# A change to a kernel

A Trainium2 kernel in raw Bass. Each change is traced through the code before it is run; then its result is given, and at the end why.

## The inputs

From the reference program:

~~~python
kernel_name = 'mk_recurrent_d1_jaxref_r8_341a5f'
_drawn_inputs = setup_inputs
def setup_inputs(seed: int=0):
    np.random.seed(seed)
    _w = jnp.asarray
    def _L0_attn_setup():
        import jax, jax.numpy as jnp
        import numpy as np
        import math
        B, S, DM = (1, 256, 512)
        H, HKV, HD = (32, 8, 128)
        EPS = 1e-06
        NEG_INF = -1e+30
        def _alibi_slopes(n_heads: int) -> np.ndarray:
            start = 2 ** (-2 ** (-(math.log2(n_heads) - 3)))
            return np.array([start * start ** i for i in range(n_heads)], dtype=np.float32)
        def _rmsnorm(t, w):
            tf = t.astype(jnp.float32)
            inv = jax.lax.rsqrt(jnp.mean(tf * tf, axis=-1, keepdims=True) + EPS)
            return (tf * inv * w).astype(t.dtype)
        key = jax.random.key(seed)
        ks = jax.random.split(key, 5)
        std = 0.02
        return {'x': jax.random.normal(ks[0], (B, S, DM), dtype=jnp.float32), 'Wq': jax.random.normal(ks[1], (H * HD, DM), dtype=jnp.float32) * std, 'Wk': jax.random.normal(ks[2], (HKV * HD, DM), dtype=jnp.float32) * std, 'Wv': jax.random.normal(ks[3], (HKV * HD, DM), dtype=jnp.float32) * std, 'Wo': jax.random.normal(ks[4], (H * HD, DM), dtype=jnp.float32).T * (std / math.sqrt(2 * 32)), 'q_norm_w': jnp.ones((HD,), dtype=jnp.float32), 'k_norm_w': jnp.ones((HD,), dtype=jnp.float32)}
    _L0_attn_in = _L0_attn_setup()
    def _L0_ffn_setup():
        import jax, jax.numpy as jnp
        import numpy as np
        B, S, H, I = (4, 256, 512, 1376)
        key = jax.random.key(seed)
        k0, k1, k2, k3 = jax.random.split(key, 4)
        scale = 0.02
        return {'x': jax.random.normal(k0, (B, S, H), dtype=jnp.float32), 'w_gate': jax.random.normal(k1, (I, H), dtype=jnp.float32) * scale, 'w_up': jax.random.normal(k2, (I, H), dtype=jnp.float32) * scale, 'w_down': jax.random.normal(k3, (H, I), dtype=jnp.float32) * scale}
    _L0_ffn_in = _L0_ffn_setup()
    _d = {'L0_attn_x': _L0_attn_in['x'], 'L0_attn_Wq': _L0_attn_in['Wq'], 'L0_attn_Wk': _L0_attn_in['Wk'], 'L0_attn_Wv': _L0_attn_in['Wv'], 'L0_attn_Wo': _L0_attn_in['Wo'], 'L0_attn_q_norm_w': _L0_attn_in['q_norm_w'], 'L0_attn_k_norm_w': _L0_attn_in['k_norm_w'], 'L0_ffn_w_gate': _L0_ffn_in['w_gate'], 'L0_ffn_w_up': _L0_ffn_in['w_up'], 'L0_ffn_w_down': _L0_ffn_in['w_down']}
    _x0 = _d['L0_attn_x']
    _d['L0_attn_x'] = jax.random.normal(jax.random.fold_in(jax.random.key(seed), 1), (2, 1024, 512), dtype=_x0.dtype)
    del _x0
    return _d
def setup_inputs(seed=0):
    import zlib
    import numpy as np
    out = dict(_drawn_inputs(seed))
    spreads = {'L0_attn_q_norm_w': (1.0, 0.6), 'L0_attn_k_norm_w': (1.0, 0.6)}
    factors = {'L0_attn_Wq': 8.0,
     'L0_attn_Wk': 8.0,
     'L0_attn_Wv': 8.0,
     'L0_attn_Wo': 8.0,
     'L0_ffn_w_gate': 8.0,
     'L0_ffn_w_up': 8.0,
     'L0_ffn_w_down': 8.0}
    for name, (base, spread) in spreads.items():
        noise = np.random.default_rng([zlib.crc32(name.encode()), seed]).standard_normal(out[name].shape)
        drawn = base * np.exp(spread * noise) if base else spread * noise
        out[name] = jnp.asarray(drawn.astype(out[name].dtype))
    for name, factor in factors.items():
        out[name] = (out[name] * factor).astype(out[name].dtype)
    return out
~~~

## The kernel

This version passes the check below. Parts that the changes do not touch are left out, as marked.

~~~python
from contextlib import ExitStack
import numpy as np
import concourse.bass as bass
from concourse import mybir
F32 = mybir.dt.float32
F32R = mybir.dt.float32r
I32 = mybir.dt.int32
ALU = mybir.AluOpType
ACT = mybir.ActivationFunctionType
AX = mybir.AxisListType
P = 128
B, S, D = 2, 1024, 512
TILES = S // P
DC = D // P
H, HKV = 32, 8
G = H // HKV
UNITS = HKV
INNER = 1376
# ... lines 19 to 25 stand in the diff
NW = D + KV
NGU = 2 * DC * P
NCH = NGU + D
NQK = (G + 1) * P
VBUFS = 4
GATES = 3
MASK = 2.0 ** 110
# ... lines 33 to 38 stand in the diff
TURNS = TILES * (TILES + 1) // 2
BEFORE = [TILES] + list(range(1, TILES))
RING_PER_STEP = 2
TURN_AT = [sum(BEFORE[1:i + 1]) - BEFORE[i] for i in range(TILES)] + [TURNS - TILES]
RBANKS = 3
RING = TURNS + RING_PER_STEP * TILES
RING_AT = [RING_PER_STEP - TILES]
# ... lines 46 to 53 left out
def ring_bank(r):
    return RING_BANK[r % RING]
# ... lines 56 to 61 left out
def build(nc, x, w_qkv, w_o, w_ffn, q_norm, k_norm, rel, slopes, inv_slopes, ident_in, out):
    ctx = ExitStack()
    with ctx:
        def sb(name, shape, dt=F32):
            return ctx.enter_context(nc.sbuf_tensor(name, shape, dt))
        def psum(name, shape):
            return ctx.enter_context(nc.psum_tensor(name, shape, F32))
        def sem(name):
            return ctx.enter_context(nc.semaphore(name))
        xT_hi, xT_lo = sb("xT_hi", [P, DC, S], F32R), sb("xT_lo", [P, DC, S], F32R)
        y = sb("y", [P, TILES, D])
        qkv_raw, o_raw = sb("qkv_raw", [P, DC, NW]), sb("o_raw", [P, G * D])
# ... lines 74 to 79 left out
        probs = [sb("probs0", [P, G, S - P]), sb("probs1", [P, G, S])]
# ... lines 81 to 85 left out
        v_nat = sb("v_nat", [P, VBUFS, P])
        rel_sb, ident = sb("rel_sb", [P, S]), sb("ident", [P, P])
        slope, inv_slope = sb("slope", [P, G]), sb("inv_slope", [P, G + 1])
        norm_w, wcol = sb("norm_w", [P, 2]), sb("wcol", [P, 1])
# ... lines 90 to 95 stand in the diff
        f_raw = [w_raw[:, k * NCH:(k + 1) * NCH] for k in range(2)]
        gu_hi, gu_lo = [[w[:, k * NGU:(k + 1) * NGU] for k in range(2)] for w in (kv_hi, kv_lo)]
        d_hi, d_lo = [[w[:, k, :] for k in range(2)] for w in (qT_hi, qT_lo)]
        probs0 = probs[0][:, :, :].rearrange("p g n -> p (g n)")
# ... lines 100 to 103 left out
        xn = probs[1][:, :, :].rearrange("p g n -> p (g n)").rearrange("p (t d) -> p t d", d=D)
        qkv_ps = psum("qkv_ps", [P, 2 * BANK])
        score_ps = psum("score_ps", [P, 2, BANK])
        ring_ps = psum("ring_ps", [P, RBANKS, BANK])
        out_ps = psum("out_ps", [P, BANK])
# ... lines 109 to 119 stand in the diff
        stats_done, mv_done = sem("stats_done"), sem("mv_done")
        xn_done, xT_turned, xT_high, xT_low = sem("xn_done"), sem("xT_turned"), sem("xT_high"), sem("xT_low")
        y_free, y_zero = sem("y_free"), sem("y_zero")
        w_high, w_split, o_high = sem("w_high"), sem("w_split"), sem("o_high")
        o_split = sem("o_split")
        projected, squared, summed, rq_done = sem("projected"), sem("squared"), sem("summed"), sem("rq_done")
        qk_done, v_staged, v_high, v_split = sem("qk_done"), sem("v_staged"), sem("v_high"), sem("v_split")
        scored, biased, exped = sem("scored"), sem("biased"), sem("exped")
        ring_full, ring_high, ring_lowd = sem("ring_full"), sem("ring_high"), sem("ring_lowd")
# ... lines 129 to 134 stand in the diff
        f_gu_done, f_silu_done, f_prod_done = sem("f_gu_done"), sem("f_silu_done"), sem("f_prod_done")
        f_high, f_low, f_down = sem("f_high"), sem("f_low"), sem("f_down")
        gate_done, gated, out_ready, stored = sem("gate_done"), sem("gated"), sem("out_ready"), sem("stored")
        wcol_done = sem("wcol_done")
        sp_passed = sem("sp_passed")
        block = ctx.enter_context(nc.Block())
        def units(b, body):
            for g in range(UNITS):
                body(b * UNITS + g, g == 0, g == UNITS - 1)
        def feed(body):
# ... lines 145 to 150 stand in the diff
        def _(sp):
            def alone(sem, value):
                sp.wait_ge(sem, value)
                sp.sem_inc(sp_passed, 1)
            def load_unit(g):
                sp.dma_start(qkv_raw[:, :, :].rearrange("p c n -> p (c n)"),
                             w_qkv[bass.ds(g, 1), :, :].rearrange("a p n -> p (a n)")).then_inc(qkv_in, 16)
            def load_o(g):
                sp.dma_start(o_raw[:, :], w_o[bass.ds(g, 1), :, :].rearrange("a p n -> p (a n)")).then_inc(o_in, 16)
            def load_inv(g):
                sp.dma_start(inv_slope[:, :], inv_slopes[bass.ds(g, 1), :, :].rearrange("a p n -> p (a n)")).then_inc(inv_in, 16)
            def load_slope(g):
                sp.dma_start(slope[:, :], slopes[bass.ds(g, 1), :, :].rearrange("a p n -> p (a n)")).then_inc(slope_in, 16)
# ... lines 164 to 176 stand in the diff
            sp.sem_inc(y_free, 1)
            for b in range(B):
                for g in range(UNITS - 1):
                    U = b * UNITS + g
                    alone(w_split, (U + 1) * DC)
# ... lines 182 to 226 left out
        def _(pe):
# ... lines 228 to 231 left out
            def project(U, i, acc, early):
                if not early:
                    pe.wait_ge(qk_done, tile(U, i) - 1)
                    pe.wait_ge(v_staged, tile(U, i) - 1)
                for c in range(DC):
                    if i == 0:
                        pe.wait_ge(w_split, U * DC + c + 1)
                    for xT, w in ((xT_hi, qkv_hi), (xT_hi, qkv_lo), (xT_lo, qkv_hi)):
                        a = xT[:, c, i * P:(i + 1) * P]
                        go, end = c == 0 and xT is xT_hi and w is qkv_hi, c == DC - 1 and xT is xT_lo
                        pe.matmul(acc[:, 0:BANK], a, w[:, c, 0:D], start=go, stop=end)
                        mm = pe.matmul(acc[:, BANK:BANK + KV], a, w[:, c, D:NW], start=go, stop=end)
                mm.then_inc(projected, 1)
            def turn_q(U, i, r, first, t):
                ring_free(U, r, first)
                pe.wait_ge(qk_done, t)
                for h in range(G):
                    tr = pe.transpose(ring_ps[:, ring_bank(r), h * P:(h + 1) * P], qk[i % 2][:, h * P:(h + 1) * P], ident[:, :])
                tr.then_inc(ring_full, 1)
            def turn_k(U, i, r, first):
                ring_free(U, r, first)
                pe.transpose(ring_ps[:, ring_bank(r), 0:P], qk[i % 2][:, G * P:NQK], ident[:, :]).then_inc(ring_full, 1)
            def scores(U, i, k, first):
                n = SCORE_AT[i] + k
                h, part = k // HEAD_CHUNKS[i], k % HEAD_CHUNKS[i]
                lo, hi = part * BANK, min((part + 1) * BANK, (i + 1) * P)
                if k == 0:
                    low = 1 if first and i == 0 else RING_AT[i] - 1
                    pe.wait_ge(ring_lowd, U * RING + low + 1)
# ... lines 261 to 267 stand in the diff
                r, p = RING_AT[i] + j, (i - 1) % TILES
                ring_free(U, r, first)
                for h in range(G):
                    if j == 0:
                        pe.wait_ge(divided, (U * TILES + i - 1) * G + h + 1)
                    tr = pe.transpose(ring_ps[:, ring_bank(r), h * P:(h + 1) * P],
                                      probs[p % 2][:, h, j * P:(j + 1) * P], ident[:, :])
                tr.then_inc(ring_full, 1)
            def weigh(U, i, j, turns, first):
# ... lines 277 to 282 left out
                for v, pt in ((v_hi, pT_hi), (v_hi, pT_lo), (v_lo, pT_hi)):
                    mm = pe.matmul(out_ps[:, :], v[:, j * P:(j + 1) * P], pt[:, slot, :],
# ... lines 285 to 287 left out
            def out_project(U, i, heads=range(G)):
                if heads[0] == 0:
                    pe.wait_ge(att_split, U * TILES + i - 1)
                for h in heads:
                    if i == 2 and h % 2 == 0:
                        pe.wait_ge(o_split, 2 * U + h // 2 + 1)
                    for a, w in ((attT_hi, o_hi), (attT_hi, o_lo), (attT_lo, o_hi)):
                        mm = pe.matmul(out_ps[:, :], a[:, h * P:(h + 1) * P], w[:, h * D:(h + 1) * D],
                                       start=(h == 0 and a is attT_hi and w is o_hi),
                                       stop=(h == G - 1 and a is attT_lo))
                if heads[-1] == G - 1:
                    mm.then_inc(out_proj, 1)
# ... lines 300 to 309 stand in the diff
                    return
                if first and i == 1:
                    pe.wait_ge(qk_done, tile(U, 2))
                    pe.wait_ge(v_staged, tile(U, 2))
                elif not (last and i >= TILES - 2):
# ... lines 315 to 324 left out
                for k in range(slots):
# ... lines 326 to 335 left out
                    if ahead and turns and k == turns + 1:
                        turn_q(U, (i + 1) % TILES, RING_AT[i] + BEFORE[i], first, tile(U, i + 1))
                        turn_k(U, (i + 1) % TILES, RING_AT[i] + BEFORE[i] + 1, first)
                    if 0 <= k - LAG < turns:
                        weigh(U, i, k - LAG, turns, first)
# ... lines 341 to 350 stand in the diff
                    n = b * CHUNKS + c
                    pe.wait_ge(f_gu_split, n + 1)
                    if c not in (0, 1):
                        pe.wait_ge(f_prod_done, n - 1)
                    for part, acc in ((0, gate_ps[k]), (1, up_ps[k])):
                        for d in range(DC):
                            for w, xT in ((gu_hi, xT_hi), (gu_hi, xT_lo), (gu_lo, xT_hi)):
                                at = (part * DC + d) * P
                                mm = pe.matmul(acc, w[k][:, at:at + P], xT[:, d, half * BANK:(half + 1) * BANK],
# ... lines 360 to 362 left out
                def down(c, k):
# ... lines 364 to 370 left out
                    for t in range(HT):
                        for a, w in ((pT_hi, d_hi), (pT_hi, d_lo), (pT_lo, d_hi)):
                            mm = pe.matmul(down_ps[t], a[:, k, t * P:(t + 1) * P], w[k],
# ... lines 374 to 376 left out
                def chunk(c, k, half):
# ... lines 378 to 381 left out
                    if c == CHUNKS - 1:
                        if b + 1 < B:
                            pe.wait_ge(f_prod_done, (b + 1) * CHUNKS)
                            for t in range(HT):
                                turn_x(b + 1, t)
                        down(c, k)
                def unit(U, first, last):
# ... lines 389 to 398 stand in the diff
                    for i in range(TILES + 2 if last else TILES):
                        if i == TILES + 1:
                            gate_up(0, 0, 0)
                        step(U, i, first, last)
# ... lines 403 to 405 left out
        def _(act):
            def square(acc, t, first):
                act.wait_ge(projected, t)
                if not first:
                    act.wait_ge(summed, t - 1)
                act.activation(qk_sq, acc[:, 0:(G + 1) * P], ACT.Square).then_inc(squared, 1)
            def stage_v(acc, i, t, early):
                if not early:
                    act.wait_ge(v_split, t - VBUFS)
                act.activation(v_nat[:, i % VBUFS, :], acc[:, BANK + P:BANK + KV], ACT.Copy).then_inc(v_staged, 1)
            def high_q(U, i, r):
                act.wait_ge(ring_full, U * RING + r + 1)
                act.activation(qT_hi[:, i % 2, :], ring_ps[:, ring_bank(r), :],
                               ACT.Copy, scale=wcol[:, 0:1]).then_inc(ring_high, 1)
            def high_k(U, i, r):
                act.wait_ge(ring_full, U * RING + r + 1)
                act.activation(kT_hi[:, i * P:(i + 1) * P], ring_ps[:, ring_bank(r), 0:P], ACT.Copy).then_inc(ring_high, 1)
            def exp(U, i, h):
                act.wait_ge(biased, U * SCORES + SCORE_AT[i] + (h + 1) * HEAD_CHUNKS[i])
                row = probs[i % 2][:, h, 0:(i + 1) * P]
                act.activation(row, row, ACT.Exp, scale=-1.0, bias=low_min[:, i % 2, h, HEAD_CHUNKS[i] - 1:HEAD_CHUNKS[i]],
                               accum_out=row_sum[:, i % 2, h:h + 1]).then_inc(exped, 1)
            def high_probs(U, i, j, first):
# ... lines 429 to 432 left out
                act.activation(pT_hi[:, n % SLOTS, :], ring_ps[:, ring_bank(r), :], ACT.Copy).then_inc(ring_high, 1)
            def high_att(U, i):
                act.wait_ge(weighed, U * TURNS + (TURN_AT[i] if i <= TILES else TURNS))
                act.activation(attT_hi[:, :], out_ps[:, :], ACT.Copy).then_inc(att_high, 1)
            def high_o(U, part, used):
                if part == 0:
                    act.wait_ge(o_in, (U + 1) * 16)
                    if used:
                        act.wait_ge(out_proj, U * TILES)
# ... lines 442 to 457 stand in the diff
                    act.wait_ge(f_in[k], (b * (CHUNKS // 2) + c // 2 + 1) * 16)
                    if c == 0:
                        act.wait_ge(biased, (b + 1) * UNITS * SCORES)
                    elif c == 1:
                        act.wait_ge(weighed, (b + 1) * UNITS * TURNS)
                    else:
                        act.wait_ge(f_gu_done, n - 1)
                    act.activation(gu_hi[k], f_raw[k][:, 0:NGU], ACT.Copy).then_inc(f_gu_high, 1)
                def high_down(c, k):
                    n = b * CHUNKS + c
                    if c not in (0, 1):
                        act.wait_ge(f_down, (n - 1) * HT)
                    act.activation(d_hi[k], f_raw[k][:, NGU:NCH], ACT.Copy).then_inc(f_d_high, 1)
# ... lines 471 to 482 stand in the diff
                        stage_v(qkv_ps, 3, tile(U, 3), True)
                        return
# ... lines 485 to 494 left out
                    for k in range(slots + 1):
                        if k < turns:
                            high_probs(U, i, k, first)
                        if ahead and turns and k == turns + 1:
                            high_q(U, (i + 1) % TILES, RING_AT[i] + BEFORE[i])
                            high_k(U, (i + 1) % TILES, RING_AT[i] + BEFORE[i] + 1)
                        if 1 <= k <= chunks and k % HEAD_CHUNKS[i] == 0:
                            exp(U, i, k // HEAD_CHUNKS[i] - 1)
                        if k < 2 and i == 1 and not first:
# ... lines 504 to 510 stand in the diff
                            high_gate_up(0, 0)
                            high_down(0, 0)
                def unit(U, first, last):
# ... lines 514 to 523 stand in the diff
                        step(U, i, first, last)
                def chunk(c, k, half):
                    n = b * CHUNKS + c
# ... lines 527 to 529 left out
                    if c not in (0, 1):
                        act.wait_ge(f_down, (n - 1) * HT)
                    act.activation(pT_hi[:, k, :], f_prod[k], ACT.Copy).then_inc(f_high, 1)
# ... lines 533 to 539 left out
                    if c in (FC, CHUNKS - 1):
                        for t in range(HT):
                            m = (0 if c == FC else HT) + t
                            act.wait_ge(f_down, (b * CHUNKS + (m // HT + 1) * FC - 1) * HT + t + 1)
                            if m >= GATES:
                                act.wait_ge(gated, b * TILES + m - GATES + 1)
                            act.activation(f_gate[m % GATES], down_ps[t], ACT.Silu).then_inc(gate_done, 1)
# ... lines 547 to 549 left out
        def _(dve):
            def sum_squares(t, first):
                dve.wait_ge(squared, t)
                if not first:
# ... lines 554 to 559 stand in the diff
                dve.tensor_tensor(out=qk[i % 2].rearrange("p (g n) -> p g n", g=G + 1),
                                  in0=acc[:, 0:(G + 1) * P].rearrange("p (g n) -> p g n", g=G + 1),
                                  in1=rq[:, :].unsqueeze(2).to_broadcast([P, G + 1, P]), op=ALU.mult).then_inc(qk_done, 1)
            def low_q(U, i, r):
                dve.wait_ge(ring_high, U * RING + r + 1)
                dve.scalar_tensor_tensor(out=qT_lo[:, i % 2, :], in0=ring_ps[:, ring_bank(r), :],
                                         scalar=wcol[:, 0:1], in1=qT_hi[:, i % 2, :].bitcast(F32),
                                         op0=ALU.mult, op1=ALU.subtract).then_inc(ring_lowd, 1)
            def low_k(U, i, r):
# ... lines 569 to 575 stand in the diff
                if k == 0 and i == 0:
                    dve.wait_ge(slope_in, (U + 1) * 16)
                if part:
                    dve.wait_ge(biased, U * SCORES + n)
# ... lines 580 to 586 stand in the diff
                r, n = RING_AT[i] + j, TURN_AT[i] + j
                dve.wait_ge(ring_high, U * RING + r + 1)
                dve.tensor_tensor(out=pT_lo[:, n % SLOTS, :], in0=ring_ps[:, ring_bank(r), :],
                                  in1=pT_hi[:, n % SLOTS, :].bitcast(F32), op=ALU.subtract).then_inc(ring_lowd, 1)
            def divide(U, i):
                dve.wait_ge(exped, (U * TILES + i + 1) * G)
                dve.reciprocal(rec[:, :], row_sum[:, i % 2, :]).then_inc(rec_done, 1)
                dve.wait_ge(rec_done, U * TILES + i + 1)
                for h in range(G):
                    row = probs[i % 2][:, h, 0:(i + 1) * P]
                    dve.tensor_scalar(row, row, rec[:, h:h + 1], None, ALU.mult).then_inc(divided, 1)
# ... lines 598 to 601 left out
            def add_y(U, i, copy):
                p = (i - 2) % TILES
                dve.wait_ge(out_proj, U * TILES + i - 1)
                if copy:
# ... lines 606 to 625 stand in the diff
            dve.wait_ge(wcol_done, 1)
# ... lines 627 to 652 stand in the diff
                    if not (first and i < 2):
                        low_att(U, i)
                    if i <= TILES and not (first and i == 0):
                        divide(U - (i == 0), (i - 1) % TILES)
                    if not (last and i >= TILES - 2) and not (first and i == 1):
# ... lines 658 to 669 left out
                    for k in range(slots):
# ... lines 671 to 680 left out
                        if k == 2 and not (last and i >= TILES - 2):
                            scale_qk(qkv_ps, (i + 2) % TILES, tile(U, i + 2))
                        if ahead and turns and k == turns + 1:
                            low_q(U, (i + 1) % TILES, RING_AT[i] + BEFORE[i])
# ... lines 685 to 692 stand in the diff
                        sum_squares(tile(U, 1), False)
                        low_q(U, 0, 0)
                        low_k(U, 0, 1)
                    for i in range(TILES + 2 if last else TILES):
                        step(U, i, first, last)
                units(b, unit)
                def chunk(c, k, half):
# ... lines 700 to 703 left out
                    dve.tensor_tensor(out=f_prod[k], in0=up_ps[k], in1=f_silu[k], op=ALU.mult).then_inc(f_prod_done, 1)
                    dve.wait_ge(f_high, n + 1)
                    dve.tensor_tensor(out=pT_lo[:, k, :], in0=f_prod[k], in1=pT_hi[:, k, :].bitcast(F32),
# ... lines 707 to 714 stand in the diff
                    for m in {FC: (0, 1), FC + 1: (2, 3), CHUNKS - 1: range(HT, TILES)}.get(c, ()):
                        dve.wait_ge(gate_done, b * TILES + m + 1)
                        dve.tensor_tensor(out=y[:, m, :], in0=y[:, m, :], in1=f_gate[m % GATES], op=ALU.mult).then_inc(gated, 1)
                        if m % HT == 0:
                            dve.wait_ge(x_again_in, (b * HALVES + m // HT + 1) * 16)
                        dve.wait_ge(gated, b * TILES + m + 1)
                        dve.tensor_tensor(out=y[:, m, :], in0=y[:, m, :], in1=x_again[:, m % HT, :], op=ALU.add).then_inc(out_ready, 1)
                feed(chunk)
        @block.gpsimd
        def _(pool):
            def chained(ins, done, count):
                ins.then_inc(pool_chain, 1)
                pool.wait_ge(pool_chain, done + count)
            def rsqrt(src, at, mul, add, factor, out, out_done, done):
                xx, aa, yy, zz = rs_x[:, at], rs_a[:, at], rs_y[:, at], rs_z[:, at]
                chained(pool.tensor_scalar(xx, src, mul, add, ALU.mult, ALU.add), done, 1)
                chained(pool.tensor_scalar(yy.bitcast(I32), xx.bitcast(I32), -0.5, RSQRT_SEED, ALU.mult, ALU.add), done, 2)
                chained(pool.tensor_tensor(out=aa, in0=yy, in1=yy, op=ALU.mult), done, 3)
                chained(pool.tensor_tensor(out=aa, in0=aa, in1=xx, op=ALU.mult), done, 4)
                chained(pool.tensor_scalar(aa, aa, -RSQRT_C1, RSQRT_C0, ALU.mult, ALU.add), done, 5)
                chained(pool.tensor_tensor(out=yy, in0=aa, in1=yy, op=ALU.mult), done, 6)
                chained(pool.tensor_tensor(out=aa, in0=yy, in1=yy, op=ALU.mult), done, 7)
                if factor is not None:
                    pool.tensor_tensor(out=zz, in0=yy, in1=factor, op=ALU.mult).then_inc(pool_side, 1)
                chained(pool.tensor_tensor(out=aa, in0=aa, in1=xx, op=ALU.mult), done, 8)
                chained(pool.tensor_scalar(xx, aa, 0.375, -1.25, ALU.mult, ALU.add), done, 9)
                chained(pool.tensor_tensor(out=aa, in0=aa, in1=xx, op=ALU.mult), done, 10)
                chained(pool.tensor_scalar(aa, aa, 1.0, 1.875, ALU.mult, ALU.add), done, 11)
                if factor is not None:
                    pool.wait_ge(pool_side, out_done)
                    pool.tensor_tensor(out=out, in0=aa, in1=zz, op=ALU.mult).then_inc(rq_done, 1)
                else:
                    pool.tensor_tensor(out=out, in0=aa, in1=yy, op=ALU.mult).then_inc(x_rs_done, 1)
            def split(hi, lo, src, high, high_count, done):
                pool.tensor_copy(hi, src).then_inc(high, 1)
                pool.wait_ge(high, high_count)
                pool.tensor_tensor(out=lo, in0=src, in1=hi.bitcast(F32), op=ALU.subtract).then_inc(done, 1)
            def low_w(U, chunks=range(DC)):
                for c in chunks:
                    pool.wait_ge(w_high, U * DC + c + 1)
                    pool.tensor_tensor(out=qkv_lo[:, c, :], in0=qkv_raw[:, c, :], in1=qkv_hi[:, c, :].bitcast(F32),
                                       op=ALU.subtract).then_inc(w_split, 1)
            def low_o(U):
                for k, part in enumerate(o_parts):
# ... lines 759 to 772 stand in the diff
                    pool.tensor_tensor(out=gu_lo[k], in0=f_raw[k][:, 0:NGU], in1=gu_hi[k].bitcast(F32),
                                       op=ALU.subtract).then_inc(f_gu_split, 1)
                def low_down(c, k):
                    pool.wait_ge(f_d_high, b * CHUNKS + c + 1)
                    pool.tensor_tensor(out=d_lo[k], in0=f_raw[k][:, NGU:NCH], in1=d_hi[k].bitcast(F32),
                                       op=ALU.subtract).then_inc(f_d_split, 1)
                def norms(U, i):
                    t = tile(U, i)
# ... lines 781 to 788 stand in the diff
                    pool.wait_ge(v_staged, tile(U, i))
                    split(v_hi[:, i * P:(i + 1) * P], v_lo[:, i * P:(i + 1) * P], v_nat[:, i % VBUFS, :], v_high, tile(U, i), v_split)
                def step(U, i, first, last):
                    if i >= TILES:
# ... lines 793 to 799 stand in the diff
                    if i == TILES - 3 and U + 1 < B * UNITS:
                        low_w(U + 1)
# ... lines 802 to 810 stand in the diff
                    if c in (0, 1):
# ... lines 812 to 823 stand in the diff
def kernel(L0_attn_x, L0_attn_Wq, L0_attn_Wk, L0_attn_Wv, L0_attn_Wo, L0_attn_q_norm_w, L0_attn_k_norm_w,
           L0_ffn_w_gate, L0_ffn_w_up, L0_ffn_w_down):
# ... lines 826 to 862 left out
~~~

## The check

Each version is built for the chip and then run in the instruction-level simulator with its race detector on. The run must end, and the outputs must be finite and agree with the reference within bounds. A version can fail by a data race, a semaphore race, a deadlock, NaN or inf, wrong values, a read of memory that it has not written, or a refusal by the build. The simulator fills memory that was never written with NaN and refuses most reads of bytes that still belong to an earlier tile.

## Change 1, to the kernel above

~~~diff
--- before.py
+++ after.py
@@ -19,7 +19,8 @@
 FC = -(-INNER // P)
 HALVES = 2
 CHUNKS = HALVES * FC
-CHAINS = UNITS * TILES + HALVES
+EARLY = 4
+CHAINS = UNITS * TILES - EARLY + HALVES
 HT = TILES // HALVES
 BANK = 512
 KV = 2 * P
@@ -33,6 +34,8 @@
 LN_EPS, RMS_EPS = 1e-5, 1e-6
 RSQRT_SEED, RSQRT_C0, RSQRT_C1 = float(0x5F1FFFF9), 0.703952253 * 2.38924456, 0.703952253
 CHAIN = 11
+EARLY_CHAIN = 9
+FIRST_X = (0, 2, HT, TILES)
 HEAD_CHUNKS = [-(-(i + 1) * P // BANK) for i in range(TILES)]
 SCORE_AT = [G * sum(HEAD_CHUNKS[:i]) for i in range(TILES + 1)]
 SCORES = SCORE_AT[TILES]
@@ -90,6 +93,7 @@
         low_min = sb("low_min", [P, 2, G, 2])
         row_sum, rec = sb("row_sum", [P, 2, G]), sb("rec", [P, G])
         sq_sum, rq = sb("sq_sum", [P, G + 1]), sb("rq", [P, G + 1])
+        early_x, early_a, early_y = [sb(name, [P, G + 1]) for name in ("early_x", "early_a", "early_y")]
         rs_x, rs_a, rs_y, rs_z = [sb(name, [P, TILES + G + 1]) for name in ("rs_x", "rs_a", "rs_y", "rs_z")]
         stats, mv = sb("stats", [P, TILES, 6]), sb("mv", [P, TILES, 2])
         w_raw = qkv_raw[:, :, :].rearrange("p c n -> p (c n)")
@@ -109,11 +113,14 @@
         gate_ps = [score_ps[:, k, :] for k in range(2)]
         up_ps = [qkv_ps[:, k * BANK:(k + 1) * BANK] for k in range(2)]
         down_ps = [ring_ps[:, k, :] for k in range(RBANKS)] + [out_ps[:, :]]
+        first_xT_ps = down_ps + down_ps
         xT_ps = gate_ps + up_ps + down_ps
         first_ps = score_ps[:, :, :].rearrange("p a n -> p (a n)")
         assert HT == len(down_ps)
         ident_loaded, rel_in, w_in = sem("ident_loaded"), sem("rel_in"), sem("w_in")
         x_in = [sem("x_in0"), sem("x_in1")]
+        first_x_in = [sem("first_x_in0"), sem("first_x_in1"), sem("first_x_in2")]
+        first_w_in = [sem(f"first_w_in{c}") for c in range(DC)]
         x_again_in = sem("x_again_in")
         qkv_in, o_in, slope_in, inv_in = sem("qkv_in"), sem("o_in"), sem("slope_in"), sem("inv_in")
         f_in = [sem("f_in0"), sem("f_in1")]
@@ -129,6 +136,7 @@
         weighed, rec_done, divided = sem("weighed"), sem("rec_done"), sem("divided")
         att_high, att_split = sem("att_high"), sem("att_split")
         out_proj, y_added = sem("out_proj"), sem("y_added")
+        early_chain = sem("early_chain")
         pool_chain, pool_side, x_rs_done = sem("pool_chain"), sem("pool_side"), sem("x_rs_done")
         f_gu_high, f_d_high = sem("f_gu_high"), sem("f_d_high")
         f_gu_split, f_d_split = sem("f_gu_split"), sem("f_d_split")
@@ -145,6 +153,14 @@
             for c in range(CHUNKS):
                 body(c, c % 2, c // FC)
         o_parts = [slice(k * 2 * D, (k + 1) * 2 * D) for k in range(2)]
+        def xT_bank(row, t):
+            return (xT_ps if row else first_xT_ps)[t]
+        def score_of(n, width, first):
+            if first and n < G:
+                return out_ps[:, 0:width] if n % 2 == 0 else ring_ps[:, ring_bank(1), 0:width]
+            return score_ps[:, n % 2, 0:width]
+        def early(t):
+            return (t - 1) % (UNITS * TILES) < EARLY
         def tile(U, i):
             return U * TILES + i + 1
         @block.sync
@@ -164,13 +180,21 @@
             def load_x(to, row, half, sem):
                 sp.dma_start(to, x[bass.ds(row, 1), half * BANK:(half + 1) * BANK, :].rearrange("a (t p) d -> p (a t) d", p=P)
                              ).then_inc(sem, 16)
-            load_x(xn[:, 0:HT, :], 0, 0, x_in[0])
-            sp.dma_start(ident[:, :], ident_in).then_inc(ident_loaded, 16)
+            def load_first_x(part):
+                lo, hi = FIRST_X[part:part + 2]
+                sp.dma_start(xn[:, lo:hi, :], x[0:1, lo * P:hi * P, :].rearrange("a (t p) d -> p (a t) d", p=P)
+                             ).then_inc(first_x_in[part], 16)
+            load_first_x(0)
+            for c in range(DC):
+                sp.dma_start(qkv_raw[:, c, :], w_qkv[0:1, :, c * NW:(c + 1) * NW].rearrange("a p n -> p (a n)")
+                             ).then_inc(first_w_in[c], 16)
+                if c == 0:
+                    sp.dma_start(ident[:, :], ident_in).then_inc(ident_loaded, 16)
+            load_first_x(1)
             sp.dma_start(norm_w[:, 0:1], q_norm).then_inc(w_in, 16)
             sp.dma_start(norm_w[:, 1:2], k_norm).then_inc(w_in, 16)
-            load_x(xn[:, HT:TILES, :], 0, 1, x_in[1])
-            load_unit(0)
             load_inv(0)
+            load_first_x(2)
             sp.dma_start(rel_sb[:, :], rel).then_inc(rel_in, 16)
             load_slope(0)
             load_o(0)
@@ -261,7 +285,7 @@
                 if not (first and n < 2):
                     pe.wait_ge(biased, U * SCORES + n - 1)
                 for q, kt in ((qT_hi, kT_hi), (qT_hi, kT_lo), (qT_lo, kT_hi)):
-                    mm = pe.matmul(score_ps[:, n % 2, 0:hi - lo], q[:, i % 2, h * P:(h + 1) * P], kt[:, lo:hi],
+                    mm = pe.matmul(score_of(n, hi - lo, first), q[:, i % 2, h * P:(h + 1) * P], kt[:, lo:hi],
                                    start=(q is qT_hi and kt is kT_hi), stop=(q is qT_lo))
                 mm.then_inc(scored, 1)
             def turn_probs(U, i, j, first):
@@ -300,10 +324,10 @@
             def step(U, i, first, last):
                 ahead = not (last and i >= TILES - 1)
                 if first and i == 0:
+                    pe.wait_ge(v_staged, tile(U, 0))
+                    project(U, 2, first_ps, True)
                     for k in range(G):
                         scores(U, 0, k, True)
-                    pe.wait_ge(biased, U * SCORES + G)
-                    project(U, 2, first_ps, True)
                     turn_q(U, 1, RING_AT[0] + BEFORE[0], True, tile(U, 1))
                     turn_k(U, 1, RING_AT[0] + BEFORE[0] + 1, True)
                     project(U, 3, qkv_ps, True)
@@ -341,10 +365,14 @@
             pe.wait_ge(ident_loaded, 16)
             def turn_x(row, t):
                 pe.wait_ge(xn_done, row * TILES + t + 1)
+                if t >= HT and row == 0:
+                    pe.wait_ge(xT_low, t - HT + 1)
+                elif t >= HT:
+                    pe.wait_ge(gate_done, (row - 1) * TILES + t + 1)
                 for c in range(DC):
-                    tr = pe.transpose(xT_ps[t][:, c * P:(c + 1) * P], xn[:, t, c * P:(c + 1) * P], ident[:, :])
+                    tr = pe.transpose(xT_bank(row, t)[:, c * P:(c + 1) * P], xn[:, t, c * P:(c + 1) * P], ident[:, :])
                 tr.then_inc(xT_turned, 1)
-            for t in range(HT):
+            for t in range(FIRST_X[1]):
                 turn_x(0, t)
             for b in range(B):
                 def gate_up(c, k, half):
@@ -389,10 +417,17 @@
                     if first:
                         pe.wait_ge(xT_low, b * TILES + 2)
                         project(U, 0, first_ps, True)
-                        for i in range(HT, TILES):
-                            turn_x(b, i)
-                        pe.wait_ge(xT_low, b * TILES + HT)
+                        if b == 0:
+                            for i in range(FIRST_X[1], HT):
+                                turn_x(b, i)
+                        else:
+                            for i in range(HT, TILES):
+                                turn_x(b, i)
+                            pe.wait_ge(xT_low, b * TILES + HT)
                         project(U, 1, qkv_ps, True)
+                        if b == 0:
+                            for i in range(HT, TILES):
+                                turn_x(b, i)
                         pe.wait_ge(xT_low, b * TILES + TILES)
                         turn_q(U, 0, 0, True, tile(U, 0))
                         turn_k(U, 0, 1, True)
@@ -442,16 +477,16 @@
                 act.activation(o_hi[:, o_parts[part]], o_raw[:, o_parts[part]], ACT.Copy).then_inc(o_high, 1)
             def high_w(U, c):
                 act.activation(qkv_hi[:, c, :], qkv_raw[:, c, :], ACT.Copy).then_inc(w_high, 1)
-            act.wait_ge(qkv_in, 16)
-            for c in range(DC):
-                high_w(0, c)
-            act.wait_ge(wcol_done, 1)
             def high_x(row, t):
                 act.wait_ge(xT_turned, row * TILES + t + 1)
                 act.activation(xT_hi[:, :, t * P:(t + 1) * P],
-                               xT_ps[t].rearrange("p (c n) -> p c n", c=DC), ACT.Copy).then_inc(xT_high, 1)
-            for t in range(HT):
-                high_x(0, t)
+                               xT_bank(row, t).rearrange("p (c n) -> p c n", c=DC), ACT.Copy).then_inc(xT_high, 1)
+            for c in range(DC):
+                act.wait_ge(first_w_in[c], 16)
+                high_w(0, c)
+                if 1 <= c <= FIRST_X[1]:
+                    high_x(0, c - 1)
+            act.wait_ge(wcol_done, 1)
             for b in range(B):
                 def high_gate_up(c, k):
                     n = b * CHUNKS + c
@@ -471,12 +506,12 @@
                 def step(U, i, first, last):
                     ahead = not (last and i >= TILES - 1)
                     if first and i == 0:
+                        square(first_ps, tile(U, 2), False)
+                        stage_v(first_ps, 2, tile(U, 2), True)
+                        high_q(U, 1, RING_AT[0] + BEFORE[0])
+                        high_k(U, 1, RING_AT[0] + BEFORE[0] + 1)
                         for h in range(G):
                             exp(U, 0, h)
-                        high_q(U, 1, RING_AT[0] + BEFORE[0])
-                        high_k(U, 1, RING_AT[0] + BEFORE[0] + 1)
-                        square(first_ps, tile(U, 2), False)
-                        stage_v(first_ps, 2, tile(U, 2), True)
                         high_o(U, 0, False)
                         high_o(U, 1, False)
                         square(qkv_ps, tile(U, 3), False)
@@ -504,7 +539,7 @@
                             high_o(U, k, True)
                         if i == TILES - 3 and k < DC and U + 1 < B * UNITS:
                             if k == 0:
-                                act.wait_ge(qkv_in, (U + 2) * 16)
+                                act.wait_ge(qkv_in, (U + 1) * 16)
                                 act.wait_ge(projected, tile(U, TILES - 1))
                             high_w(U + 1, k)
                         if i == TILES and k == LAG + 1:
@@ -514,10 +549,13 @@
                     if first:
                         square(first_ps, tile(U, 0), True)
                         stage_v(first_ps, 0, tile(U, 0), True)
-                        for t in range(HT, TILES):
+                        for t in range(HT, TILES) if b else range(FIRST_X[1], HT):
                             high_x(b, t)
                         square(qkv_ps, tile(U, 1), False)
                         stage_v(qkv_ps, 1, tile(U, 1), True)
+                        if b == 0:
+                            for t in range(HT, TILES):
+                                high_x(b, t)
                         high_q(U, 0, 0)
                         high_k(U, 0, 1)
                     for i in range(TILES + 2 if last else TILES):
@@ -554,6 +592,29 @@
                     dve.wait_ge(rq_done, t - 1)
                 dve.tensor_reduce(sq_sum[:, :], qk_sq.rearrange("p (g n) -> p g n", g=G + 1),
                                   AX.X, ALU.add).then_inc(summed, 1)
+                if early(t):
+                    dve.wait_ge(summed, t)
+                    b, nth = divmod(t - 1, UNITS * TILES)
+                    if nth == 0:
+                        dve.wait_ge(inv_in, (b * UNITS + 1) * 16)
+                    early_rsqrt(sq_sum[:, :], slice(0, G + 1), 1.0 / P, RMS_EPS, 1 + b * EARLY + nth)
+                    dve.scalar_tensor_tensor(out=rq[:, :], in0=early_y[:, :], scalar=0.375, in1=inv_slope[:, :],
+                                             op0=ALU.mult, op1=ALU.mult).then_inc(rq_done, 1)
+            def early_rsqrt(src, at, mul, add, nth):
+                xx, aa, yy = early_x[:, at], early_a[:, at], early_y[:, at]
+                done = nth * EARLY_CHAIN
+                def chained(ins, count):
+                    ins.then_inc(early_chain, 1)
+                    dve.wait_ge(early_chain, done + count)
+                chained(dve.tensor_scalar(xx, src, mul, add, ALU.mult, ALU.add), 1)
+                chained(dve.tensor_scalar(yy.bitcast(I32), xx.bitcast(I32), -0.5, RSQRT_SEED, ALU.mult, ALU.add), 2)
+                chained(dve.tensor_tensor(out=aa, in0=yy, in1=yy, op=ALU.mult), 3)
+                chained(dve.scalar_tensor_tensor(out=aa, in0=aa, scalar=-RSQRT_C1, in1=xx, op0=ALU.mult, op1=ALU.mult), 4)
+                chained(dve.scalar_tensor_tensor(out=yy, in0=aa, scalar=RSQRT_C0, in1=yy, op0=ALU.add, op1=ALU.mult), 5)
+                chained(dve.tensor_tensor(out=aa, in0=yy, in1=yy, op=ALU.mult), 6)
+                chained(dve.tensor_tensor(out=aa, in0=aa, in1=xx, op=ALU.mult), 7)
+                chained(dve.scalar_tensor_tensor(out=aa, in0=aa, scalar=-1.25 / 0.375, in1=aa, op0=ALU.add, op1=ALU.mult), 8)
+                chained(dve.scalar_tensor_tensor(out=yy, in0=aa, scalar=1.875 / 0.375, in1=yy, op0=ALU.add, op1=ALU.mult), 9)
             def scale_qk(acc, i, t):
                 dve.wait_ge(rq_done, t)
                 dve.wait_ge(v_staged, t)
@@ -569,7 +630,7 @@
                 dve.wait_ge(ring_high, U * RING + r + 1)
                 dve.tensor_tensor(out=kT_lo[:, i * P:(i + 1) * P], in0=ring_ps[:, ring_bank(r), 0:P],
                                   in1=kT_hi[:, i * P:(i + 1) * P].bitcast(F32), op=ALU.subtract).then_inc(ring_lowd, 1)
-            def bias(U, i, k):
+            def bias(U, i, k, first=False):
                 n = SCORE_AT[i] + k
                 h, part = k // HEAD_CHUNKS[i], k % HEAD_CHUNKS[i]
                 lo, hi = part * BANK, min((part + 1) * BANK, (i + 1) * P)
@@ -580,7 +641,7 @@
                 dve.wait_ge(scored, U * SCORES + n + 1)
                 at = S - (i + 1) * P + lo
                 dve.tensor_tensor_reduce(
-                    out=probs[i % 2][:, h, lo:hi], in0=score_ps[:, n % 2, 0:hi - lo], in1=rel_sb[:, at:at + hi - lo],
+                    out=probs[i % 2][:, h, lo:hi], in0=score_of(n, hi - lo, first), in1=rel_sb[:, at:at + hi - lo],
                     scale=slope[:, h:h + 1], scalar=low_min[:, i % 2, h, 0:1] if part else 3.0e38,
                     op0=ALU.add, op1=ALU.min, accum_out=low_min[:, i % 2, h, part:part + 1]).then_inc(biased, 1)
             def low_probs(U, i, j):
@@ -606,20 +667,29 @@
                     dve.tensor_copy(y[:, p, :], out_ps[:, :]).then_inc(y_added, 1)
                 else:
                     dve.tensor_tensor(out=y[:, p, :], in0=out_ps[:, :], in1=y[:, p, :], op=ALU.add).then_inc(y_added, 1)
+            def tile_stats(row, lo, hi):
+                for t in range(lo, hi):
+                    dve.bn_stats(stats[:, t, :], xn[:, t, :]).then_inc(stats_done, 1)
+                dve.wait_ge(stats_done, row * TILES + hi)
+                for t in range(lo, hi):
+                    dve.bn_aggr(mv[:, t, :], stats[:, t, :]).then_inc(mv_done, 1)
             def row_stats(row):
                 for half in range(HALVES):
-                    dve.wait_ge(x_in[half], (row + 1) * 16)
-                    for t in range(half * HT, (half + 1) * HT):
-                        dve.bn_stats(stats[:, t, :], xn[:, t, :]).then_inc(stats_done, 1)
-                    dve.wait_ge(stats_done, row * TILES + (half + 1) * HT)
-                    for t in range(half * HT, (half + 1) * HT):
-                        dve.bn_aggr(mv[:, t, :], stats[:, t, :]).then_inc(mv_done, 1)
-            def normalise_x(row, half):
-                dve.wait_ge(x_rs_done, row * HALVES + half + 1)
-                for t in range(half * HT, (half + 1) * HT):
+                    dve.wait_ge(x_in[half], row * 16)
+                    tile_stats(row, half * HT, (half + 1) * HT)
+            def normalise_x(row, lo, hi):
+                for t in range(lo, hi):
                     dve.tensor_scalar(xn[:, t, :], xn[:, t, :], mv[:, t, 0:1], rs_y[:, t:t + 1],
                                       ALU.subtract, ALU.mult).then_inc(xn_done, 1)
-            row_stats(0)
+            dve.wait_ge(first_x_in[0], 16)
+            tile_stats(0, 0, FIRST_X[1])
+            dve.wait_ge(mv_done, FIRST_X[1])
+            early_rsqrt(mv[:, 0:FIRST_X[1], 1], slice(0, FIRST_X[1]), 1.0, LN_EPS, 0)
+            dve.tensor_scalar(rs_y[:, 0:FIRST_X[1]], early_y[:, 0:FIRST_X[1]], 0.375, None, ALU.mult).then_inc(x_rs_done, 1)
+            dve.wait_ge(x_rs_done, 1)
+            normalise_x(0, 0, FIRST_X[1])
+            dve.wait_ge(first_x_in[1], 16)
+            tile_stats(0, FIRST_X[1], FIRST_X[2])
             dve.wait_ge(w_in, 32)
             dve.scalar_tensor_tensor(out=wcol[:, :], in0=norm_w[:, 0:1], scalar=float(P) ** -0.5, in1=norm_w[:, 1:2],
                                      op0=ALU.mult, op1=ALU.mult).then_inc(wcol_done, 1)
@@ -627,26 +697,30 @@
             def low_x(row, t):
                 dve.wait_ge(xT_high, row * TILES + t + 1)
                 dve.tensor_tensor(out=xT_lo[:, :, t * P:(t + 1) * P],
-                                  in0=xT_ps[t].rearrange("p (c n) -> p c n", c=DC),
+                                  in0=xT_bank(row, t).rearrange("p (c n) -> p c n", c=DC),
                                   in1=xT_hi[:, :, t * P:(t + 1) * P].bitcast(F32), op=ALU.subtract).then_inc(xT_low, 1)
-            normalise_x(0, 0)
             for c in range(DC // 2):
                 dve.wait_ge(w_high, c + 1)
                 dve.tensor_tensor(out=qkv_lo[:, c, :], in0=qkv_raw[:, c, :], in1=qkv_hi[:, c, :].bitcast(F32),
                                   op=ALU.subtract).then_inc(w_split, 1)
-            for t in range(HT):
+                low_x(0, c)
+            dve.wait_ge(x_rs_done, 2)
+            normalise_x(0, FIRST_X[1], FIRST_X[2])
+            dve.wait_ge(first_x_in[2], 16)
+            tile_stats(0, FIRST_X[2], FIRST_X[3])
+            for t in range(FIRST_X[1], HT):
                 low_x(0, t)
             dve.wait_ge(rel_in, 16)
             for b in range(B):
                 def step(U, i, first, last):
                     ahead = not (last and i >= TILES - 1)
                     if first and i == 0:
+                        scale_qk(qkv_ps, 1, tile(U, 1))
                         for k in range(G):
-                            bias(U, 0, k)
-                        scale_qk(qkv_ps, 1, tile(U, 1))
+                            bias(U, 0, k, True)
+                        sum_squares(tile(U, 2), False)
                         low_q(U, 1, RING_AT[0] + BEFORE[0])
                         low_k(U, 1, RING_AT[0] + BEFORE[0] + 1)
-                        sum_squares(tile(U, 2), False)
                         scale_qk(first_ps, 0, tile(U, 2))
                         sum_squares(tile(U, 3), False)
                         return
@@ -685,8 +759,12 @@
                             low_k(U, (i + 1) % TILES, RING_AT[i] + BEFORE[i] + 1)
                 def unit(U, first, last):
                     if first:
-                        normalise_x(b, 1)
-                        sum_squares(tile(U, 0), True)
+                        if b == 0:
+                            sum_squares(tile(U, 0), True)
+                            dve.wait_ge(x_rs_done, 3)
+                            normalise_x(b, HT, TILES)
+                        else:
+                            sum_squares(tile(U, 0), True)
                         for t in range(HT, TILES):
                             low_x(b, t)
                         scale_qk(first_ps, 0, tile(U, 0))
@@ -707,8 +785,10 @@
                                       op=ALU.subtract).then_inc(f_low, 1)
                     if c == FC + 2 and b + 1 < B:
                         row_stats(b + 1)
-                    if c == CHUNKS - 2 and b + 1 < B:
-                        normalise_x(b + 1, 0)
+                    if c in (CHUNKS - 4, CHUNKS - 2) and b + 1 < B:
+                        half = (c - CHUNKS + 4) // 2
+                        dve.wait_ge(x_rs_done, 1 + HALVES + half + 1)
+                        normalise_x(b + 1, half * HT, (half + 1) * HT)
                     if c == CHUNKS - 1 and b + 1 < B:
                         for t in range(HT):
                             low_x(b + 1, t)
@@ -759,14 +839,15 @@
                     pool.wait_ge(o_high, 2 * U + k + 1)
                     pool.tensor_tensor(out=o_lo[:, part], in0=o_raw[:, part], in1=o_hi[:, part].bitcast(F32),
                                        op=ALU.subtract).then_inc(o_split, 1)
-            def x_norms(row, half):
-                at = slice(half * HT, (half + 1) * HT)
+            def x_norms(row, half, first=0):
+                at = slice(half * HT + first, (half + 1) * HT)
                 pool.wait_ge(mv_done, row * TILES + (half + 1) * HT)
-                rsqrt(mv[:, at, 1], at, 1.0, LN_EPS, None, rs_y[:, at], row * HALVES + half + 1, (row * CHAINS + half) * CHAIN)
-            for half in range(HALVES):
-                x_norms(0, half)
+                rsqrt(mv[:, at, 1], at, 1.0, LN_EPS, None, rs_y[:, at], None, (row * CHAINS + half) * CHAIN)
+            pool.wait_ge(x_rs_done, 1)
+            x_norms(0, 0, FIRST_X[1])
             pool.wait_ge(w_split, DC // 2)
             low_w(0, range(DC // 2, DC))
+            x_norms(0, 1)
             for b in range(B):
                 def low_gate_up(c, k):
                     pool.wait_ge(f_gu_high, b * CHUNKS + c + 1)
@@ -781,8 +862,9 @@
                     if i % TILES == 0:
                         pool.wait_ge(inv_in, (U + 1 + i // TILES) * 16)
                     pool.wait_ge(summed, t)
-                    rsqrt(sq_sum[:, :], slice(TILES, TILES + G + 1), 1.0 / P, RMS_EPS, inv_slope[:, :], rq[:, :], t,
-                          ((b + 1) * HALVES + t - 1) * CHAIN)
+                    count = t - (b + 1) * EARLY
+                    rsqrt(sq_sum[:, :], slice(TILES, TILES + G + 1), 1.0 / P, RMS_EPS, inv_slope[:, :], rq[:, :], count,
+                          ((b + 1) * HALVES + count - 1) * CHAIN)
                 def split_v(U, i, first):
                     if i == 0 and not first:
                         pool.wait_ge(weighed, U * TURNS)
@@ -793,7 +875,7 @@
                         low_gate_up(i - TILES, i - TILES)
                     if i == TILES:
                         low_down(0, 0)
-                    if not (last and i >= TILES - 2):
+                    if not (last and i >= TILES - 2) and not early(tile(U, i + 2)):
                         norms(U, i + 2)
                     if i == 1:
                         low_o(U)
@@ -802,9 +884,6 @@
                     if i < TILES:
                         split_v(U, i, first)
                 def unit(U, first, last):
-                    if first:
-                        norms(U, 0)
-                        norms(U, 1)
                     for i in range(TILES + 2 if last else TILES):
                         step(U, i, first, last)
                 def chunk(c, k, half):
@@ -812,12 +891,10 @@
                         return
                     low_down(c - 1, 1 - k)
                     low_gate_up(c, k)
-                    if c == CHUNKS - 2 and b + 1 < B:
-                        x_norms(b + 1, 0)
+                    if c in (CHUNKS - 6, CHUNKS - 4) and b + 1 < B:
+                        x_norms(b + 1, (c - CHUNKS + 6) // 2)
                     if c == CHUNKS - 1:
                         low_down(c, k)
-                        if b + 1 < B:
-                            x_norms(b + 1, 1)
                 units(b, unit)
                 feed(chunk)
 _INS = ["x", "w_qkv", "w_o", "w_ffn", "q_norm", "k_norm", "rel", "slopes", "inv_slopes", "ident"]
~~~

### Trace

1. Hunks in order.
 - Constants: `EARLY = 4`, `CHAINS` = 64-4+2 = 62, `EARLY_CHAIN = 9`, `FIRST_X = (0, 2, 4, 8)`.
 - Buffers: `early_x/a/y`, 20 bytes per partition each.
 - Banks and semaphores: `first_xT_ps`, `first_x_in`, `first_w_in`, `early_chain`, `score_of`, `xT_bank`.
 - SP: x of row 0 arrives in three parts, the weights of unit 0 in four.
 - PE: the four scores of tile 0 go to `out_ps` and `ring_bank(1)`; project 2 precedes them; `turn_x` gains waits and moves.
 - ACT: `high_w`/`high_x` interleave, the `qkv_in` count drops by 16, step 0 is reordered.
 - DVE: takes over the rsqrt of tiles 0 to 3 and of x tiles 0 and 1.
 - Pool: `norms` recounted, `x_norms` moved to chunks 16 and 18.

2. Is the short rsqrt the same function? With a = y*y*x, the old form gives y*(0.375a²-1.25a+1.875). The new one forms (a-1.25/0.375)*a, adds 1.875/0.375, multiplies by y, and the caller multiplies by 0.375. The values agree. The first correction, `(aa * -RSQRT_C1) * xx` and then `(aa + RSQRT_C0) * yy`, also matches.

3. Early-chain counts: x uses nth 0 (waits 1..9), tiles of batch 0 use nth 1..4 and batch 1 uses 5..8 through `1 + b * EARLY + nth`. Each call makes nine increments, all on DVE. The Trainium skill warns that a same-engine read after write needs a semaphore; each step waits on the one before, `sq_sum` is covered by `dve.wait_ge(summed, t)`, and `rq` by the `rq_done` wait in `scale_qk`. `early_y` is read after wait 9.

4. Pool-chain counts. Batch 0: x calls start at 0 and 11; t=5 has count 1, base (2+0)*11 = 22; t=64 has count 60, base 61*11. Row 1 x calls start at 62*11 and 63*11. Batch 1: t=69, count 61, base (4+60)*11 = 64*11. All contiguous. `pool_side` rises once per non-early tile, so count 61 at t=69 agrees.

5. Do two engines incrementing `rq_done` make a wait ambiguous? DVE gives 1..4. Pool gives 5 only after `summed` 5, and `sum_squares(5)` has waited for `rq_done` 4. At t=65 DVE already passed `rq_done` 64 in `scale_qk`. `x_rs_done`: DVE gives 1, pool begins with `pool.wait_ge(x_rs_done, 1)` and gives 2, 3, then 4, 5 in row 1; DVE waits 1+2+half+1 = 4, 5. `w_split`: DVE gives 1, 2 and pool waits for 2. The increments are serial.

6. Is `rq` overwritten while `scale_qk` reads it? DVE order is sum 1, scale 1, sum 2, scale 2, bias, sum 3, scale 3, sum 4; each rq write follows the last reader, with nine waited DVE instructions in between. `inv_slope`: `load_inv(0)` is waited at nth 0 with (b*8+1)*16, 144 in batch 1, as the removed `norms(U, 0)` did. The SP guard before its reload is left out.

7. Input semaphores. `x_in` now serves row 1 only, and `row_stats(1)` waits 16. `qkv_in` first serves unit 1, and U=0 waits (0+1)*16. Each first weight chunk has its own semaphore. `load_unit(1)` follows `w_split` 4, so all readers of `qkv_raw` are done.

8. Startup. DVE normalises x 0,1, takes stats of 2,3 (`mv_done` 4), then for c=0,1 lows the weight and `low_x(0,c)`. ACT makes w 0, w 1, x 0, w 2, x 1, w 3. Pool meets `mv_done` 4, gives `x_rs_done` 2, then w 2,3. PE projects tile 0 at `w_split` 4, turns x 2,3, projects tile 1 (needs only `xT_low` 2), then turns 4..7. ACT squares tile 0, handles x 2,3, then `square` t=2 needs `summed` 1; DVE gives that after `low_x` 2,3. Pool's third x result needs `mv_done` 8, which DVE supplies before those `low_x` calls. No cycle.

9. PSUM for x. Row 0: t=0..3 use three ring banks and `out_ps`; t=4 waits `xT_low` 1, t=7 waits 4, so both readers have left. Project 0 uses score banks and project 1 `qkv_ps`, untouched by row 0. Row 1: t=4..7 reuse `down_ps`, read last by the Silu of m=t; the wait is `gate_done` t+1. The older `xT_low` 12 wait before project 1 stays for batch 1.

10. Can project 2 overwrite `first_ps` while tile 0 is read? `turn_q(U, 0, ...)` waited `qk_done` 1, and `v_staged` 1 covers square and stage. Scores of tile 0: `ring_lowd` 2 says `low_k` has left `ring_bank(1)`; `xT_low` 8 frees `out_ps`. n=2 waits biased 1, n=3 waits biased 2; the same two banks are chosen by bias with first True. Only i=0 has n < 4.

11. What follows in those banks? `turn_q` of tile 1 is r = -6+8 = 2, `turn_k` is r=3. `RING_BANK` is left out; a plain three-bank turn puts them in banks 2 and 0, clear of bank 1. Later users follow the step 1 wait `qk_done` tile(U,2), and DVE issues `scale_qk` of tile 2 after all four biases. That wait also guards `score_ps` for n=4.

12. Step 0 liveness. PE: project 2, four scores, turn tile 1, project 3. DVE: scale 2, four biases, sum 3. ACT: square 3 needs `summed` 2, already given; `high_q(1)` needs scores 3, which needs biased 2 from DVE only; the exps follow. Project 3 into `qkv_ps` is behind `qk_done` 2, and `scale_qk` waits `v_staged`.

13. FFN end. Stats of row 1 come at c=13, pool norms at 16 and 18, DVE normalise at 18 and 20. Pool at 18 needs ACT's gate/up copy, hence gate_up 16, which needs products through chunk 14, all before DVE's c=20. `xn_done` reaches 16 before batch 1 turns t=4. `mv` and `rs_y` of row 0 were consumed long before.

14. Operand legality: new DVE operations use SBUF fp32, with the seed step through I32 views as pool used; `mv[:, 0:2, 1]` matches a width of 2. Names passed as parameter `early` shadow the function only where it is not called.

15. No fault stands on the printed lines. The riskiest access is the score in `ring_bank(1)`, closed by `ring_lowd` before it and `qk_done` after it, with `RING_BANK` unseen. The forecast is a pass, with residual risk in the omitted ring map and SP guards.

Verdict before the run: it passes the check (chance of passing: 85 in 100).

### Result

The version passed the check.

## Why change 1 passed

A near version failed with a data race:

~~~text
PsumBankConflict: PSUM bank conflict (core 0): DVE READ(out_ps) and the earlier PE WRITE(out_ps) both use PSUM bank 7, partitions 0-31, and nothing orders them: the earlier instruction is PE instruction #121 and engine DVE is only synchronized with PE instructions through #112.
Prior Instruction I-584 :  PE Matmult out=[dt.float32@out_ps_set+384:[[512, 128], [1, 128]]] in=[dt.float32r@kv_hi_set:[[2048, 128], [1, 128]], dt.float32r@qT_lo_set+384:[[1024, 128], [1, 128]]] start_tensor_calc=False stop_tensor_calc=True tile_size=(128, 128) tile_position=(0, 0)  update:S[scored]++1
[cut]
~~~

From that version to this one:

~~~diff
--- before.py
+++ after.py
@@ -158,5 +158,5 @@
         def score_of(n, width, first):
             if first and n < G:
-                return out_ps[:, n * P:n * P + width]
+                return out_ps[:, 0:width] if n % 2 == 0 else ring_ps[:, ring_bank(1), 0:width]
             return score_ps[:, n % 2, 0:width]
         def early(t):
@@ -283,5 +283,5 @@
                     low = 1 if first and i == 0 else RING_AT[i] - 1
                     pe.wait_ge(ring_lowd, U * RING + low + 1)
-                if not (first and n < G):
+                if not (first and n < 2):
                     pe.wait_ge(biased, U * SCORES + n - 1)
                 for q, kt in ((qT_hi, kT_hi), (qT_hi, kT_lo), (qT_lo, kT_hi)):
@@ -366,6 +366,8 @@
             def turn_x(row, t):
                 pe.wait_ge(xn_done, row * TILES + t + 1)
-                if row == 0 and t >= HT:
+                if t >= HT and row == 0:
                     pe.wait_ge(xT_low, t - HT + 1)
+                elif t >= HT:
+                    pe.wait_ge(gate_done, (row - 1) * TILES + t + 1)
                 for c in range(DC):
                     tr = pe.transpose(xT_bank(row, t)[:, c * P:(c + 1) * P], xn[:, t, c * P:(c + 1) * P], ident[:, :])
~~~

The riskiest point is tile 0's four scores, which leave the score banks so that `project(U, 2, first_ps, True)` can run first.

They now use two banks, `out_ps` for even n and `ring_bank(1)` for odd n. The wait `pe.wait_ge(biased, U * SCORES + n - 1)` applies from n = 2. Score 2 therefore starts only after bias 0 has read `out_ps`, and score 3 only after bias 1 has read the ring bank. While DVE reads one bank, PE writes the other.

The near version put all four in `out_ps` at `n * P` and skipped the wait for `n < G`. Its columns were disjoint but its bank was not. The message names a PE write at `out_ps_set+384`, which is n = 3, as instruction #121, with DVE synchronized through #112. Each score is three matmuls, so #112 likely ends score 0 and the read is likely `bias` k = 0.

The rule comes from the message (same PSUM bank and partitions, nothing orders the two) and from the Trainium skill's PSUM page, which guards by bank × quadrant, not by address.

Before the scores, the `ring_lowd` wait of 2 frees the ring bank and `xT_low` 8 frees `out_ps`. Afterwards `pe.wait_ge(qk_done, tile(U, 2))` holds step 1 until all four biases are done.

On a chip. No chip run of this version is shown, and a pass in the simulator leaves that open.

The trace in hindsight. The forecast was right. Step 10 decided it: "n=2 waits biased 1, n=3 waits biased 2", which recounts correctly from `U * SCORES + n - 1`. The pool bases 22, 61*11, 62*11, 63*11 and 64*11 and the early-chain indices 0, 1..4 and 5..8 also recount.

Step 11 rested on a guess, "a plain three-bank turn", because `RING_BANK` and the body of `ring_free` are left out. Step 6 left the SP guard on `inv_slope` open. The pass settles both for the simulator's race detector only. Step 9's `gate_done` wait is sound, but no run shows its absence alone (not run).

To carry over. When a change moves PE outputs into a PSUM bank that another engine is still reading, check the ordering per bank and quadrant, not per column slice, and match each reuse of a bank to a wait on its last reader.
